# Splitting the last output block into two column halves across the combine matmuls, the output arithmetic and the stores

A Trainium2 kernel in raw Bass, reviewed for correctness before it was run.

## The reference

~~~python
import numpy as np
import jax
import jax.numpy as jnp
def _softmax(x, axis=-1):
    return jax.nn.softmax(x, axis=axis)
def _gelu(x):
    return jax.nn.gelu(x, approximate=True)
def _silu(x):
    return jax.nn.silu(x)
def _sigmoid(x):
    return jax.nn.sigmoid(x)
def _layernorm(x, axis=-1, eps=1e-05):
    m = jnp.mean(x, axis=axis, keepdims=True)
    v = jnp.var(x, axis=axis, keepdims=True)
    return (x - m) / jnp.sqrt(v + eps)
def _scatter_add(tgt, idx, src, axis=0):
    return tgt.at[idx].add(src)
def _segment_sum(src, seg, n):
    return jax.ops.segment_sum(src, seg, n)
kernel_name = 'mk_gnn_preln_d1_gnn_r32_7f1e64'
def setup_inputs(seed: int=0):
    np.random.seed(seed)
    _w = jnp.asarray
    def _rec_inputs():
        import jax
        import jax.numpy as jnp
        _gk = jax.random.key(seed)
        x = -0.0003929 + 0.9999 * jax.random.normal(jax.random.fold_in(_gk, 1), (512, 1024), jnp.float32)
        _s = jax.random.randint(jax.random.fold_in(_gk, 2), (4096,), 0, 512, jnp.int32)
        _d = jax.random.randint(jax.random.fold_in(_gk, 3), (4096,), 0, 512, jnp.int32)
        _loop = jnp.arange(512, dtype=jnp.int32)
        src = jnp.concatenate([_s, _d, _loop])
        dst = jnp.concatenate([_d, _s, _loop])
        _o = jnp.argsort(dst, stable=True)
        src = src[_o]
        dst = dst[_o]
        return (x, src, dst)
    x, src, dst = _rec_inputs()
    def _L0_gnn_setup():
        import jax, jax.numpy as jnp
        import numpy as np
        NH, NO = (128, 384)
        N = NH + NO
        E_HH, E_OO, E_HO = (256, 1280, 512)
        E = E_HH + E_OO + E_HO
        D = 1024
        key = jax.random.key(seed)
        ks = jax.random.split(key, 12)
        w = lambda k, s: jax.random.normal(k, s, jnp.float32) * 0.02
        return {'n_f': jax.random.normal(ks[0], (N, D), jnp.float32), 'W_hh': w(ks[1], (2 * D, D)), 'b_hh': jnp.zeros((D,), jnp.float32), 'W_oo': w(ks[2], (2 * D, D)), 'b_oo': jnp.zeros((D,), jnp.float32), 'W_ho': w(ks[3], (2 * D, D)), 'b_ho': jnp.zeros((D,), jnp.float32), 'W_a': w(ks[4], (D, 1)), 'b_a': jnp.zeros((1,), jnp.float32), 'W_hn': w(ks[5], (2 * D, D)), 'b_hn': jnp.zeros((D,), jnp.float32), 'W_on': w(ks[6], (2 * D, D)), 'b_on': jnp.zeros((D,), jnp.float32), 'edge_src': jax.random.randint(ks[7], (E,), 0, N, jnp.int32), 'edge_dst': jax.random.randint(ks[8], (E,), 0, N, jnp.int32)}
    _L0_gnn_all = _L0_gnn_setup()
    _L0_gnn_in = {k: v for k, v in _L0_gnn_all.items() if k in ('W_hh', 'b_hh', 'W_oo', 'b_oo', 'W_ho', 'b_ho', 'W_a', 'b_a', 'W_hn', 'b_hn', 'W_on', 'b_on')}
    del _L0_gnn_all
    return {'x': x, 'src': src, 'dst': dst, 'L0_gnn_W_hh': _L0_gnn_in['W_hh'], 'L0_gnn_b_hh': _L0_gnn_in['b_hh'], 'L0_gnn_W_oo': _L0_gnn_in['W_oo'], 'L0_gnn_b_oo': _L0_gnn_in['b_oo'], 'L0_gnn_W_ho': _L0_gnn_in['W_ho'], 'L0_gnn_b_ho': _L0_gnn_in['b_ho'], 'L0_gnn_W_a': _L0_gnn_in['W_a'], 'L0_gnn_b_a': _L0_gnn_in['b_a'], 'L0_gnn_W_hn': _L0_gnn_in['W_hn'], 'L0_gnn_b_hn': _L0_gnn_in['b_hn'], 'L0_gnn_W_on': _L0_gnn_in['W_on'], 'L0_gnn_b_on': _L0_gnn_in['b_on']}
def reference(x, src, dst, L0_gnn_W_hh, L0_gnn_b_hh, L0_gnn_W_oo, L0_gnn_b_oo, L0_gnn_W_ho, L0_gnn_b_ho, L0_gnn_W_a, L0_gnn_b_a, L0_gnn_W_hn, L0_gnn_b_hn, L0_gnn_W_on, L0_gnn_b_on):
    import jax
    import jax.numpy as jnp
    def _L0_gnn_ref(n_f, W_hh, b_hh, W_oo, b_oo, W_ho, b_ho, W_a, b_a, W_hn, b_hn, W_on, b_on, edge_src, edge_dst):
        import jax, jax.numpy as jnp
        import numpy as np
        NH, NO = (128, 384)
        N = NH + NO
        E_HH, E_OO, E_HO = (256, 1280, 512)
        E = E_HH + E_OO + E_HO
        D = 1024
        feat = jnp.concatenate([n_f[edge_src], n_f[edge_dst]], axis=1)
        e_hh = jax.nn.relu(feat[:E_HH] @ W_hh + b_hh)
        e_oo = jax.nn.relu(feat[E_HH:E_HH + E_OO] @ W_oo + b_oo)
        e_ho = jax.nn.relu(feat[E_HH + E_OO:] @ W_ho + b_ho)
        e_f = jnp.concatenate([e_hh, e_oo, e_ho], axis=0)
        logit = (e_f @ W_a + b_a)[:, 0]
        m = jax.lax.stop_gradient(jax.ops.segment_max(logit, edge_dst, num_segments=N))
        ex = jnp.exp(logit - m[edge_dst])
        den = jax.ops.segment_sum(ex, edge_dst, num_segments=N)
        alpha = ex / den[edge_dst]
        z_f = jax.ops.segment_sum(alpha[:, None] * n_f[edge_src], edge_dst, num_segments=N)
        nf2 = jnp.concatenate([n_f, z_f], axis=1)
        h_new = jax.nn.relu(nf2[:NH] @ W_hn + b_hn)
        o_new = jax.nn.relu(nf2[NH:] @ W_on + b_on)
        return jnp.concatenate([h_new, o_new], axis=0)
    h = jnp.maximum(_layernorm(x, axis=-1), 0.0)
    x = x + _L0_gnn_ref(h, L0_gnn_W_hh, L0_gnn_b_hh, L0_gnn_W_oo, L0_gnn_b_oo, L0_gnn_W_ho, L0_gnn_b_ho, L0_gnn_W_a, L0_gnn_b_a, L0_gnn_W_hn, L0_gnn_b_hn, L0_gnn_W_on, L0_gnn_b_on, src, dst)
    return x
_drawn_inputs = setup_inputs
def setup_inputs(seed=0):
    import zlib
    import numpy as np
    out = dict(_drawn_inputs(seed))
    spreads = {'L0_gnn_b_hh': (0.0, 2.0),
     'L0_gnn_b_oo': (0.0, 2.0),
     'L0_gnn_b_ho': (0.0, 0.8),
     'L0_gnn_b_hn': (0.0, 0.1),
     'L0_gnn_b_on': (0.0, 0.1)}
    factors = {'L0_gnn_W_hh': 8.0, 'L0_gnn_W_oo': 8.0, 'L0_gnn_W_ho': 6.667, 'L0_gnn_W_a': 6.285}
    for name, (base, spread) in spreads.items():
        noise = np.random.default_rng([zlib.crc32(name.encode()), seed]).standard_normal(out[name].shape)
        drawn = base * np.exp(spread * noise) if base else spread * noise
        out[name] = jnp.asarray(drawn.astype(out[name].dtype))
    for name, factor in factors.items():
        out[name] = (out[name] * factor).astype(out[name].dtype)
    return out
~~~

## The kernel before

This version passed the check below.

Parts that the change does not touch are left out, as marked.

~~~python
import concourse.bass as bass
from concourse import mybir
from contextlib import ExitStack
P = 128
N, D = 512, 1024
NB = N // P
KT = D // P
HALF = 512
NHALF = D // HALF
E_HH, E_OO = 256, 1280
E_HO = 8704 - E_HH - E_OO
T_HH, T_OO, T_HO = E_HH // P, E_OO // P, E_HO // P
T_ALL = T_HO + T_OO + T_HH
T_NODE = T_HO + T_OO
KC = 4
PH_HO, PH_OO, PH_HH, PH_TOP, PH_G = 0, 8, 16, 24, 32
PARTS = (tuple(range(T_HO // 2)), tuple(range(T_HO, T_NODE)), tuple(range(T_HO // 2, T_HO)), tuple(range(T_NODE, T_ALL)))
PART_BANKS = (4, 0, 2, 0)
HH_BANKS = (2, 4)
TOP_PAIRS = ((1, 0), (2, 1))
G_PAIRS = ((0, 2), (1, 0))
PART_ENDS = (14, 19, 33, 34)
COUNTED = sum(PARTS, ())
HOTS = 16
STEPS = 12
CHUNKS = 40
RAW = 4
SPLIT = 3
PH_Z = 36
TR_BANK = (4, 5, 4, 5)
ORDER = (0, 1, 2, 3)
OUTS = ((1, 0, 0), (1, 1, 1), (0, 0, 6), (2, 0, 2), (2, 1, 3), (0, 1, 7), (3, 0, 0), (3, 1, 1))
EXPS = (2, 6, 8, 10)
LATE_EXPS = (4, 12, 14, 16)
Q_EVACS = (1, 2, 6, 7, 8)
Q_STORES = (0, 16, 80, 96, 112)
P_STORES = (32, 32, 64, 64)
Q_ENDS = (6, 8, 14, 16)
SLOTS = 5
HO_RUNS = (0, 12, 23, 34, 45)
OO_RUNS = (0, 3, 6, 8)
OO_SLOTS = (1, 2, 3, 0)
LAG = 4
FINE = 50
AHEAD = tuple(range(SLOTS, SLOTS + 12))
HH_STEPS = (49, 51)
UNCHANGED = 1024.0
PACK = 4096
EMPTY = -3.0e38
TINY = 1.0e-30
EPS = 1e-5
UNSPLIT = (*range(PH_HH, PH_TOP), *range(PH_TOP, PH_G, 2), *range(PH_Z, CHUNKS))
IN_PARTS = tuple(c for c in range(CHUNKS) if c not in UNSPLIT)
def order(c):
    return IN_PARTS.index(c)
def upper(c):
    return (order(c) + 1) % SPLIT
def column(n):
    if n < T_HO:
        return HO_RUNS[n % SLOTS] + n // SLOTS
    n -= T_HO
    return T_HO + OO_RUNS[n % 4] + n // 4
SLOT_OF = [n % SLOTS if n < T_HO else OO_SLOTS[(n - T_HO) % 4] for n in range(T_NODE)]
VISIT = [SLOT_OF[:n].count(SLOT_OF[n]) for n in range(T_NODE)]
P_VISIT = [sum(SLOT_OF[m] == SLOT_OF[n] and m not in AHEAD for m in range(n)) for n in range(T_NODE)]
def done_before(n):
    return max(m for m in range(n) if SLOT_OF[m] == SLOT_OF[n]) + 1
def build(nc, x, src, dst, w_chunks, biases, w_a, b_a, out):
    f32, f32r, bf16, f16 = mybir.dt.float32, mybir.dt.float32r, mybir.dt.bfloat16, mybir.dt.float16
    i32, i16 = mybir.dt.int32, mybir.dt.int16
    ALU = mybir.AluOpType
    ACT = mybir.ActivationFunctionType
    AX = mybir.AxisListType
    def dram(name, shape):
        return nc.dram_tensor(name, shape, f32, kind="Internal").ap()
# ... lines 76 to 79 left out
    with ExitStack() as ctx:
        def sb(name, shape, dt):
            return ctx.enter_context(nc.sbuf_tensor(name, shape, dt))
        def shared(*specs):
            got = []
            for spec in specs[:-1]:
                with nc.sbuf_tensor(*spec) as t:
                    got.append(t)
            return got + [sb(*specs[-1])]
        def sem(name):
            return ctx.enter_context(nc.semaphore(name))
        x_place, h_t = shared(("x_place", [P, 2, NHALF, NB, HALF], f32), ("h_t", [P, 2, KT, N], f32r))
        x_again = x_place[:, 1]
        g_raw, raw = shared(("g_raw", [P, RAW, KC, HALF], f32r), ("raw", [P, RAW, KC, HALF], f32))
        z_parts, step_rows, w_hi = shared(("z_parts", [P, 6, D], f32), ("step_rows", [P, STEPS, 2, N], bf16),
                                          ("w_hi", [P, SPLIT, KC, HALF], f32r))
        w_lo = g_raw
        gath = sb("gath", [P, 2, SLOTS, D], f32)
        feat, partial = shared(("feat", [P, 2 * KT, E_HH], f32), ("partial", [P, NB, D], f32))
        count_rows, g_on_left, h_sb = shared(("count_rows", [P, NB, 4, N], bf16),
                                                      ("g_on_left", [P, 2, NB, HALF], f32r),
                                                      ("h_sb", [P, NB, D], f32))
        sums_buf, att_t, stage = shared(("sums_buf", [P, 2, 2, 2, N], i32), ("att_t", [P, 2, NB, N], f32r),
                                        ("stage", [P, 2, NB, HALF], f32))
        rows = count_rows.rearrange("p b s n -> p (b s n)")
        row_dst = rows.rearrange("p (g j m) -> p g j m", g=HOTS, j=2)
# ... lines 106 to 113 left out
        early_p = [*(feat[:, 4 * a:4 * a + 4].rearrange("p k e -> p (k e)") for a in range(4)), *(quarters[:, a] for a in range(3))]
        g_on_right, bias, bias_parts = shared(("g_on_right", [P, NB, HALF], f32r), ("bias", [P, 2, D], f32),
                                              ("bias_parts", [P, 2, D], f32r))
        h_block = bias[:, 0].rearrange("p (k n) -> p k n", n=P)
# ... lines 118 to 122 left out
        row_of = sb("row_of", [8, 6], f32)
        g_split = [(g_on_left[:, 0], g_on_left[:, 1]), (g_on_right[:, :], h_t[:, 0, 0:NB])]
        z_sb = z_parts[:, 2 * upper(PH_Z - 2)]
        z_t = z_parts[:, 2 * upper(PH_Z - 1)].rearrange("p (k n) -> p k n", n=P)
# ... lines 127 to 162 left out
        bank = [ctx.enter_context(nc.psum_tensor(f"bank{i}", [P, HALF], f32)) for i in range(6)]
        wa_places = ctx.enter_context(nc.psum_tensor("wa_places", [P, NHALF, HALF], f32))
# ... lines 165 to 169 left out
        def g_bank(q, b):
            return bank[2 * G_PAIRS[q][b // 2] + b % 2]
        def row_bank(k):
            return bank[(4, 2)[k // (KT // 2)] + k % 2]
        s_x = [sem(f"x_landed{b}") for b in range(NB)]
        s_idx, s_const, s_bias, s_tabs = sem("indices_landed"), sem("constants_landed"), sem("bias_landed"), sem("pair_tables_cleared")
# ... lines 176 to 202 left out
        s_hrows, s_z, s_zev, s_ztr, s_ztev = sem("h_rows_reloaded"), sem("z_ready"), sem("z_evacuated"), sem("z_transposed"), sem("z_t_ready")
        s_fin, s_out, s_stored = sem("product_ready"), sem("out_ready"), sem("out_stored")
        s_dve = sem("vector_step")
        block = ctx.enter_context(nc.Block())
# ... lines 207 to 209 left out
        def _(sp):
# ... lines 211 to 250 left out
            sp.dma_start(tab_sb[0], pair_tab["ho"].rearrange("(b p n) o -> p b (n o)", p=P, n=N)).then_inc(s_tab[0], 16)
            sp.wait_ge(s_scat[1], 16 * (T_HO // 2))
            for a in range(2):
                sp.dma_start(ho_odd[a], pair_tab["ho_odd"].rearrange("(b p n) o -> p b (n o)", p=P, n=N)[:, 2 * a:2 * a + 2]
                             ).then_inc(s_tab[0], 16)
            sp.wait_ge(s_logit, max(AHEAD) + 1)
            sp.dma_start(early_rows[:, :, :], blocks(h_dram)[:, 0:3]).then_inc(s_hrows, 16)
            sp.wait_ge(s_wused, PH_Z - 2)
            sp.dma_start(h_last, blocks(h_dram)[:, 3]).then_inc(s_hrows, 16)
            def load_block(odd, n):
                b = ORDER[n]
                sp.dma_start((tab_sb[1], oo_odd)[odd][:, b],
                             pair_tab[("oo", "oo_odd")[odd]].rearrange("(b p n) o -> b p (n o)", p=P, n=N)[b]
                             ).then_inc(s_block[odd][b], 16)
            sp.wait_ge(s_scat[2], 16 * (T_OO // 2))
            sp.wait_ge(s_logit, T_NODE - 1)
            load_block(0, 0)
            load_block(0, 1)
            sp.wait_ge(s_scat[3], 16 * (T_OO // 2))
            sp.wait_ge(s_logit, T_NODE)
            load_block(1, 0)
            load_block(1, 1)
            for n in range(2, NB):
                load_block(0, n)
                load_block(1, n)
            sp.wait_ge(s_wused, PH_Z)
            load(PH_Z)
            load(PH_Z + 1)
            for half in range(NHALF):
                sp.dma_start(x_again[:, half], blocks(x)[:, :, half * HALF:(half + 1) * HALF]).then_inc(s_xre, 16)
            load(PH_Z + 2)
            load(PH_Z + 3)
            for n, (b, half, _) in enumerate(OUTS):
                sp.wait_ge(s_out, n + 1)
                sp.dma_start(out[b * P:(b + 1) * P, half * HALF:(half + 1) * HALF],
                             partial[:, b, half * HALF:(half + 1) * HALF]).then_inc(s_stored, 16)
            sp.wait_ge(s_stored, 16 * NB * NHALF)
        @block.scalar
        def _(act):
            act.wait_ge(s_warm, 1)
            nc.scalar.activation(warm[:, :], warm[:, :], ACT.Sqrt)
            def std(b):
                act.wait_ge(s_var, b + 1)
                nc.scalar.activation(rstd[:, 1, b:b + 1], rstd[:, 0, b:b + 1], ACT.Sqrt).then_inc(s_std, 1)
            def split_hi(c, parts=(0, 1)):
                act.wait_ge(s_raw[c % RAW], 16 * (c // RAW + 1))
                if c >= SPLIT:
                    act.wait_ge(s_wused, IN_PARTS[order(c) - SPLIT] + 1)
                for n in parts:
                    k = slice(n * KC // 2, (n + 1) * KC // 2)
                    nc.scalar.activation(w_hi[:, upper(c), k], raw[:, c % RAW, k], ACT.Copy).then_inc(s_whi, 1)
            for b in range(NB):
                if b % 2 == 0:
                    std(b)
                    std(b + 1)
                if b == 2:
                    split_hi(0, (0,))
                act.wait_ge(s_norm, b // 2 + 1)
                nc.scalar.activation(h_sb[:, b], x_sb[:, b], ACT.Relu, bias=rstd[:, 3, b:b + 1],
                                     scale=rstd[:, 2, b:b + 1]).then_inc(s_h, 1)
            def transposed_hi(first):
                for k in range(first, first + KT // 2):
                    act.wait_ge(s_tr, k + 1)
                    nc.scalar.activation(h_t[:, 0, k], bank[k][:, :], ACT.Copy).then_inc(s_thi, 1)
            transposed_hi(0)
            split_hi(0, (1,))
            transposed_hi(KT // 2)
            act.sem_inc(s_qev, 1)
            def store_half(kind, table, half):
                act.dma_start(blocks(node_tab[kind][table])[:, :, half * HALF:(half + 1) * HALF], stage[:, half]
                              ).then_inc((s_pst, s_qst)[table], 16)
            def store_p(n, kind):
                act.wait_ge(s_pev, n + 2)
                store_half(kind, 0, n % 2)
            def copy_wa():
                act.wait_ge(s_const, 32)
                act.wait_ge(s_tlo, KT)
                for half in range(NHALF):
                    i = nc.scalar.activation(wa_places[:, half], wa[:, half * HALF:(half + 1) * HALF], ACT.Copy)
                i.then_inc(s_wa, 1)
            def evacuate_q(n, kind):
# ... lines 332 to 338 left out
            def evacuate_q_right():
                act.wait_ge(s_pst, P_STORES[1])
                for b in range(NB):
                    act.wait_ge(s_qright, b + 1)
                    nc.scalar.activation(stage[:, 1, b], phase_bank(3, b)[:, :], ACT.Copy).then_inc(s_qev, 1)
                    act.wait_ge(s_qev, Q_EVACS[1] + b + 1)
                    act.dma_start(blocks(node_tab["ho"][1])[:, b, HALF:D], stage[:, 1, b]).then_inc(s_qst, 16)
                    if b == NB - 2:
                        split_hi(9)
# ... lines 348 to 376 left out
            def evacuate_sums(n):
# ... lines 378 to 381 left out
                for b in range(2):
                    i = nc.scalar.activation(step_sums[:, n % 2, b], bank[PART_BANKS[n] + b][:, :], ACT.Copy)
                i.then_inc(s_cev, 1)
            def features(first):
# ... lines 386 to 457 left out
            def upper_att(n):
                act.wait_ge(s_attr, n + 1)
                nc.scalar.activation(att_hi[:, ORDER[n]] if n else att_0, bank[TR_BANK[n]][:, :], ACT.Copy).then_inc(s_athi, 1)
            def evacuate_z(half):
                act.wait_ge(s_z, half + 1)
                nc.scalar.activation(z_sb[:, half * HALF:(half + 1) * HALF], bank[6 + half][:, :], ACT.Copy).then_inc(s_zev, 1)
            def evacuate_z_t(part):
                act.wait_ge(s_ztr, part + 1)
                nc.scalar.activation(z_t[:, part * NB:(part + 1) * NB].rearrange("p k n -> p (k n)"), bank[6 + part][:, :],
                                     ACT.Copy).then_inc(s_ztev, 1)
# ... lines 468 to 484 left out
        def _(dve):
# ... lines 486 to 490 left out
            def variance(b):
# ... lines 492 to 495 left out
                step(nc.vector.bn_aggr(mv[:, b], stats[:, b]))
                nc.vector.tensor_scalar(rstd[:, 0, b:b + 1], mv[:, b, 1:2], EPS, None, ALU.add).then_inc(s_var, 1)
            for b in range(0, NB, 2):
                pair = slice(b, b + 2)
# ... lines 500 to 546 left out
            nc.vector.scalar_tensor_tensor(out=pair_hh[:, :], in0=f_dst[:, T_NODE:T_ALL], scalar=float(N),
                                           in1=f_src[:, T_NODE:T_ALL], op0=ALU.mult, op1=ALU.add).then_inc(s_index, 1)
            def evacuate_p(n):
                dve.wait_ge(s_wused, 2 * n + 2)
# ... lines 551 to 553 left out
            def edges(n):
# ... lines 555 to 568 left out
                nc.vector.scalar_tensor_tensor(out=p, in0=p, scalar=0.0, in1=wa_places.rearrange("p a d -> p (a d)"), op0=ALU.max, op1=ALU.mult,
                                               accum_out=logit[:, at:at + 1]).then_inc(s_logit, 1)
            split_lo(2)
            odd, flip = row_of[:, 4:5], row_of[:, 5:6]
# ... lines 573 to 579 left out
            nc.vector.scalar_tensor_tensor(out=bias_rows, in0=bias_rows.bitcast(f32), scalar=flip, in1=bias_raw,
                                           op0=ALU.mult, op1=ALU.add).then_inc(s_brow, 1)
            split_lo(3)
            dve.wait_ge(s_bias, 16)
# ... lines 584 to 631 left out
            def weigh_hh(half):
# ... lines 633 to 641 left out
                if half:
                    nc.vector.tensor_tensor(logit_hh[:, :], logit_half[:, 0], logit_half[:, 1], ALU.add).then_inc(s_hhlog, 1)
            def sum_h_block():
                dve.wait_ge(s_logit, max(AHEAD) + 1)
                nc.vector.tensor_tensor(h_block, h_t[:, 0, :, 0:P].bitcast(f32), h_t[:, 1, :, 0:P].bitcast(f32), ALU.add
                                        ).then_inc(s_hblock, 1)
# ... lines 648 to 662 left out
            def peak_ho():
# ... lines 664 to 670 left out
                step(nc.vector.tensor_scalar(minus_m, m1, ba[:, 0:1], None, ALU.add))
                nc.vector.tensor_scalar(bias1, minus_m, -1.0, ba[:, 0:1], ALU.mult, ALU.add).then_inc(s_peak, 1)
            dve.wait_ge(s_iota, 1)
            dve.wait_ge(s_tr, KT)
            def weigh_exps(n, pieces=(0, 1)):
# ... lines 676 to 680 left out
                if 1 in pieces:
                    step(nc.vector.tensor_tensor(tab_sb[2][:, b], tab_sb[2][:, b], counts[:, 2, b], ALU.mult))
                    nc.vector.tensor_tensor(tab_sb[0][:, b], tab_sb[0][:, b], tab_sb[2][:, b], ALU.add).then_inc(s_wexp, 1)
            dve.wait_ge(s_hd, 16)
            dve.wait_ge(s_wa, 1)
# ... lines 686 to 755 left out
            def late_peak(b):
                at = slice(b, b + 1)
                dve.wait_ge(s_block[0][b], 16)
                dve.wait_ge(s_block[1][b], 16)
                step(nc.vector.tensor_tensor(tab_sb[1][:, b], tab_sb[1][:, b], oo_odd[:, b], ALU.max))
                step(nc.vector.tensor_reduce(pk_ho[:, at], tab_sb[1][:, b], AX.X, ALU.max))
                step(nc.vector.scalar_tensor_tensor(out=minus_m[:, at], in0=pk_ho[:, at], scalar=-1.0, in1=minus_m1[:, at],
                                                    op0=ALU.mult, op1=ALU.min))
                nc.vector.scalar_tensor_tensor(out=bias2[:, at], in0=minus_m[:, at], scalar=ba[:, 0:1], in1=ba[:, 0:1],
                                               op0=ALU.subtract, op1=ALU.add).then_inc(s_peak, 1)
            def lower_att(n):
                b = ORDER[n]
                dve.wait_ge(s_athi, n + 1)
                nc.vector.tensor_tensor(att_lo[:, b], bank[TR_BANK[n]][:, :], att_hi[:, b].bitcast(f32), ALU.subtract
                                        ).then_inc(s_atlo, 1)
            def attention(n):
                b = ORDER[n]
                dve.wait_ge(s_exp, LATE_EXPS[n])
                step(nc.vector.tensor_tensor(tab_sb[1][:, b], tab_sb[1][:, b], counts[:, 1, b], ALU.mult))
                dve.wait_ge(s_wexp, n + 1)
                nc.vector.scalar_tensor_tensor(out=att[:, b], in0=tab_sb[0][:, b], scalar=drop_exp[:, b:b + 1],
                                               in1=tab_sb[1][:, b], op0=ALU.mult, op1=ALU.add,
                                               accum_out=den[:, 0, b:b + 1]).then_inc(s_att, 1)
            late_peak(ORDER[0])
            weigh_exps(0)
            attention(0)
            g_lo(1)
            weigh_exps(1)
            late_peak(ORDER[1])
            weigh_exps(2, (0,))
            attention(1)
            late_peak(ORDER[2])
            lower_att(1)
            weigh_exps(2, (1,))
            attention(2)
            weigh_exps(3)
            late_peak(ORDER[3])
            lower_att(2)
            attention(3)
            lower_att(3)
            dve.wait_ge(s_att, NB)
            step(nc.vector.tensor_scalar(den[:, 0], den[:, 0], TINY, None, ALU.max))
            step(nc.vector.reciprocal(den[:, 1], den[:, 0]))
            dve.wait_ge(s_xre, 32)
            for n, (b, half, at) in enumerate(OUTS):
                cols = slice(half * HALF, (half + 1) * HALF)
                dve.wait_ge(s_fin, n + 1)
                step(nc.vector.scalar_tensor_tensor(out=partial[:, b, cols], in0=bank[at][:, :],
                                                    scalar=den[:, 1, b:b + 1], in1=partial[:, b, cols],
                                                    op0=ALU.mult, op1=ALU.add))
                nc.vector.scalar_tensor_tensor(out=partial[:, b, cols], in0=partial[:, b, cols], scalar=0.0,
                                               in1=x_again[:, half, b], op0=ALU.max, op1=ALU.add).then_inc(s_out, 1)
        @block.tensor
        def _(pe):
            def products(to, hi, lo, c, k, first, last):
                w_high, w_low = w_hi[:, upper(c), k], w_lo[:, c % RAW, k]
                nc.tensor.matmul(to, hi, w_high, start=first, stop=False)
                nc.tensor.matmul(to, hi, w_low, start=False, stop=False)
                return nc.tensor.matmul(to, lo, w_high, start=False, stop=last)
            pe.wait_ge(s_iota, 1)
            def transpose_h(b, first, n):
                pe.wait_ge(s_h, b + 1)
                for k in range(first, first + n):
                    i = nc.tensor.transpose(bank[k][:, b * P:(b + 1) * P], h_sb[:, b, k * P:(k + 1) * P], ident[:, :])
                    if b == NB - 1:
                        i.then_inc(s_tr, 1)
            transpose_h(0, 0, KT)
            transpose_h(1, 0, KT)
            for first in (0, KT // 2):
                transpose_h(2, first, KT // 2)
                transpose_h(3, first, KT // 2)
            def add_bias(to, n, half):
                nc.tensor.matmul(to, pick[:, n], bias_parts[:, 1, half * HALF:(half + 1) * HALF], start=True, stop=False)
            def weights(chunk, k):
                if k % (KC // 2) == 0:
                    pe.wait_ge(s_wlo, 2 * order(chunk) + (k // (KC // 2) + 1))
            def right_products():
                for b in range(NB):
                    if b == 2:
                        pe.wait_ge(s_qev, Q_EVACS[1])
                    for j in range(2):
                        for k in range(KC):
                            kk = KC * j + k
                            if b == 0:
                                weights(6 + j, k)
# ... lines 841 to 854 left out
            def node_products(base, n):
                half = n % 2
                phase = n + 4 * (base == PH_OO)
                for j in range(2):
                    c = base + 2 * n + j
                    for pair in range(2):
                        if (j, pair) == (0, 1):
                            second_pair(phase)
                        for k in range(KC):
                            kk = KC * j + k
                            weights(c, k)
                            for b in (2 * pair, 2 * pair + 1):
                                to = phase_bank(phase, b)[:, :]
                                if phase == 0 and (b == 2 * pair or b > kk):
                                    pe.wait_ge(s_tlo, max(kk, b) + 1)
                                biased = base == PH_OO and n < 2
                                if biased and kk == 0:
# ... lines 872 to 888 left out
            def transpose_rows(first):
                for k in range(first, first + 2):
                    for j in range(2):
                        side, kk = divmod(2 * k + j, KT)
                        for e in range(T_HH):
                            i = nc.tensor.transpose(row_bank(k)[:, (2 * j + e) * P:(2 * j + e + 1) * P],
                                                    hh_rows[2 * side + e][:, kk * P:(kk + 1) * P], ident[:, :])
                    i.then_inc(s_tr, 1)
# ... lines 897 to 902 left out
            def count_group():
                g = counted[0]
                counted[0] += 1
                part = next(n for n in range(4) if g < PART_ENDS[n])
                first = PART_ENDS[part - 1] if part else 0
                if g == first and part == 0:
                    pe.wait_ge(s_qev, Q_EVACS[4])
                if g == first and part == 2:
                    pe.wait_ge(s_hhhalf, 1)
                if g == first and part == 3:
                    pe.wait_ge(s_cev, 2)
                pe.wait_ge(s_one, g + 1)
                pe.wait_ge(s_steps, g + 1)
                for j in range(2):
                    for b in range(2):
                        i = nc.tensor.matmul(bank[PART_BANKS[part] + b][:, :], row_dst[:, g % HOTS, j, b * P:(b + 1) * P],
                                             row_src(g)[:, j], start=(g, j) == (first, 0),
                                             stop=(g, j) == (PART_ENDS[part] - 1, 1))
                i.then_inc(s_oused, 1)
            pe.wait_ge(s_brow, 1)
# ... lines 923 to 927 left out
            pe.wait_ge(s_feat, KT)
            for half in range(NHALF):
                if half:
                    pe.wait_ge(s_cev, 1)
                for j in range(4):
                    c = PH_HH + 4 * half + j
                    pe.wait_ge(s_raw[c % RAW], 16 * (c // RAW + 1))
                    for k in range(KC):
                        kk = KC * j + k
                        for e in range(T_HH):
                            if kk == 0:
                                add_bias(bank[HH_BANKS[half] + e][:, :], 1, half)
                            m = nc.tensor.matmul(bank[HH_BANKS[half] + e][:, :], feat[:, kk, e * P:(e + 1) * P],
                                                 raw[:, c % RAW, k], start=False, stop=kk == 2 * KT - 1)
                        if k == KC - 1:
                            m.then_inc(s_wused, 1)
                        count_group()
                        if half and kk in (5, 10):
                            count_group()
            for half in range(NHALF):
                if half:
                    pe.wait_ge(s_hhhalf, 2)
# ... lines 950 to 952 left out
                for j in range(4):
                    c = PH_TOP + 4 * half + j
                    if j % 2 == 0:
                        pe.wait_ge(s_raw[c % RAW], 16 * (c // RAW + 1))
                        for k in range(KC):
                            kk = KC * (j // 2) + k
                            if kk == 0:
                                add_bias(top_bank(half, 0)[:, :], 2, half)
                            m = nc.tensor.matmul(top_bank(half, 0)[:, :], h_block[:, kk], raw[:, c % RAW, k],
                                                 start=False, stop=kk == KT - 1)
                    else:
                        for pair in ((1,), (2, 3)):
# ... lines 965 to 969 left out
                            for k in range(KC):
                                kk = KC * (j // 2) + k
                                weights(c, k)
                                for b in pair:
                                    if kk == 0:
                                        add_bias(top_bank(half, b)[:, :], 3, half)
                                    m = products(top_bank(half, b)[:, :], h_t[:, 0, kk, b * P:(b + 1) * P],
                                                 h_t[:, 1, kk, b * P:(b + 1) * P], c, k, False, kk == KT - 1)
                    m.then_inc(s_wused, 1)
            def g_products(q, j, pair):
# ... lines 980 to 989 left out
            g_products(0, 0, 1)
            g_products(0, 1, 0)
            g_products(0, 1, 1)
            g_products(1, 0, 0)
            g_products(1, 1, 0)
            pe.wait_ge(s_glo, 1)
            g_products(1, 0, 1)
            g_products(1, 1, 1)
            def stay_awake(n):
                for _ in range(n):
                    nc.tensor.matmul(bank[4][:, :], pick[:, 0], pick[:, :, :].rearrange("p a m -> p (a m)"), start=True, stop=True)
            def transpose_att(n):
                pe.wait_ge(s_att, n + 1)
                if n == 2:
                    pe.wait_ge(s_athi, 1)
                if n == 3:
                    pe.wait_ge(s_atlo, 1)
                for a in range(NB):
                    i = nc.tensor.transpose(bank[TR_BANK[n]][:, a * P:(a + 1) * P], att[:, ORDER[n], a * P:(a + 1) * P],
                                            ident[:, :])
                i.then_inc(s_attr, 1)
            def z_products(half):
                for a in range(NB):
                    i = nc.tensor.matmul(bank[6 + half][:, :], att_0[:, a * P:(a + 1) * P],
                                         h_rows[a][:, half * HALF:(half + 1) * HALF], start=a == 0, stop=a == NB - 1)
                i.then_inc(s_z, 1)
            def transpose_z(part):
                for k in range(NB):
                    kk = NB * part + k
                    i = nc.tensor.transpose(bank[6 + part][:, k * P:(k + 1) * P], z_sb[:, kk * P:(kk + 1) * P], ident[:, :])
                i.then_inc(s_ztr, 1)
            def combine(n, half):
                b, _, at = OUTS[n]
                for a in range(NB):
                    hi, lo = att_hi[:, b, a * P:(a + 1) * P], att_lo[:, b, a * P:(a + 1) * P]
                    nc.tensor.matmul(bank[at][:, :], hi, g_split[half][0][:, a], start=a == 0, stop=False)
                    nc.tensor.matmul(bank[at][:, :], hi, g_split[half][1][:, a], start=False, stop=False)
                    i = nc.tensor.matmul(bank[at][:, :], lo, g_split[half][0][:, a], start=False, stop=a == NB - 1)
                i.then_inc(s_fin, 1)
            def h_node_products(half):
                for j in range(2):
                    c = PH_Z + 2 * half + j
                    pe.wait_ge(s_raw[c % RAW], 16 * (c // RAW + 1))
                    for k in range(KC):
                        kk = KC * j + k
                        i = nc.tensor.matmul(bank[6 + half][:, :], z_t[:, kk], raw[:, c % RAW, k],
                                             start=kk == 0, stop=kk == KT - 1)
                i.then_inc(s_fin, 1)
            pe.wait_ge(s_glo, 1)
            stay_awake(8)
            pe.wait_ge(s_logit, T_NODE)
            stay_awake(8)
            pe.wait_ge(s_peak, 1)
            stay_awake(8)
            pe.wait_ge(s_peak, 2)
            stay_awake(8)
            transpose_att(0)
            pe.wait_ge(s_hrows, 32)
            pe.wait_ge(s_athi, 1)
            z_products(0)
            z_products(1)
            transpose_att(1)
            pe.wait_ge(s_zev, 2)
            transpose_z(0)
            transpose_z(1)
            pe.wait_ge(s_atlo, 1)
            pe.wait_ge(s_glo, 2)
            combine(0, 0)
            combine(1, 1)
            transpose_att(2)
            pe.wait_ge(s_ztev, 2)
            h_node_products(0)
            transpose_att(3)
            pe.wait_ge(s_atlo, 2)
            combine(3, 0)
            combine(4, 1)
            h_node_products(1)
            pe.wait_ge(s_atlo, 3)
            pe.wait_ge(s_out, 2)
            combine(6, 0)
            combine(7, 1)
        @block.gpsimd
        def _(pool):
            nc.gpsimd.memset(warm[:, :], 1.0).then_inc(s_warm, 1)
            nc.gpsimd.memset(pick[:, :, :].bitcast(f32), 0.0).then_inc(s_zero, 1)
            nc.gpsimd.memset(bias_parts[:, 1].bitcast(f32), 0.0).then_inc(s_zero, 1)
            nc.gpsimd.memset(empty, EMPTY).then_inc(s_empty, 1)
            nc.gpsimd.memset(ident[:, :], 0.0)
            nc.gpsimd.iota(node_row[:, :], [[1, N]], base=0, channel_multiplier=0,
                           allow_small_or_imprecise_dtypes=True).then_inc(s_node, 1)
            pool.wait_ge(s_node, 1)
            nc.gpsimd.affine_select(out=ident[:, :], in_=ident[:, :], compare_op=ALU.not_equal, fill=1.0, base=0,
                                    pattern=[[-1, P]], channel_multiplier=1).then_inc(s_iota, 1)
            pool.wait_ge(s_index, 1)
            pool.wait_ge(s_hd, 16)
            pool.wait_ge(s_tr, KT)
            for side, nodes in ((0, i_src), (1, i_dst)):
                for e in range(T_HH):
                    at = T_NODE + e
                    nc.gpsimd.indirect_dma_start(hh_rows[2 * side + e], None, h_dram[:, :],
                                                 bass.IndirectOffsetOnAxis(ap=nodes[:, at:at + 1], axis=0)
                                                 ).then_inc(s_hh_rows, 16)
            def p_rows(n):
                kind, slot, at = "ho" if n < T_HO else "oo", SLOT_OF[n], column(n)
                nc.gpsimd.indirect_dma_start(edge_p[:, slot], None, node_tab[kind][0][:, :],
                                             bass.IndirectOffsetOnAxis(ap=i_src[:, at:at + 1], axis=0)
                                             ).then_inc(s_prow[slot], 16)
            def q_rows(n):
                kind, slot, at = "ho" if n < T_HO else "oo", SLOT_OF[n], column(n)
                nc.gpsimd.indirect_dma_start(edge_q[:, slot], None, node_tab[kind][1][:, :],
                                             bass.IndirectOffsetOnAxis(ap=q_index[:, at:at + 1], axis=0),
                                             bounds_check=N - 1, oob_is_err=False).then_inc(s_qrow[slot], 16)
            def scatter(n):
                at = column(n)
                side = 0 if n < T_HO else 2
                kind, table = (("ho", "ho_odd", "oo", "oo_odd")[side + n % 2], side + n % 2)
                landed = (n if n < T_HO else n - T_HO) // 2
                pool.wait_ge(s_logit, n + 1)
                if landed:
                    pool.wait_ge(s_scat[table], 16 * landed)
                nc.gpsimd.indirect_dma_start(pair_tab[kind][:, :], bass.IndirectOffsetOnAxis(ap=cell[:, at:at + 1], axis=0),
                                             logit[:, at:at + 1], None).then_inc(s_scat[table], 16)
            pool.wait_ge(s_tabs, 80)
            pool.wait_ge(s_norm, 2)
# ... lines 1114 to 1117 left out
            for n in AHEAD:
                at = column(n)
                if n == AHEAD[-1]:
                    pool.wait_ge(s_wa, 1)
                nc.gpsimd.indirect_dma_start(early_p[AHEAD.index(n)], None, node_tab["ho"][0][:, :],
                                             bass.IndirectOffsetOnAxis(ap=i_src[:, at:at + 1], axis=0)
                                             ).then_inc(s_early[AHEAD.index(n)], 16)
            pool.wait_ge(s_qst, Q_STORES[2])
# ... lines 1126 to 1146 left out
def kernel(x, src, dst, L0_gnn_W_hh, L0_gnn_b_hh, L0_gnn_W_oo, L0_gnn_b_oo, L0_gnn_W_ho, L0_gnn_b_ho,
# ... lines 1148 to 1151 left out
    def chunks(w, first, n, half):
        w = np.asarray(w).reshape(2 * KT, P, NHALF, HALF)[first:first + n * KC, :, half]
        return w.reshape(n, KC, P, HALF).transpose(0, 2, 1, 3)
    order = [chunks(w, k, 2, half) for w in (L0_gnn_W_ho, L0_gnn_W_oo) for k in (0, KT) for half in range(NHALF)]
    order += [chunks(L0_gnn_W_hh, 0, 4, half) for half in range(NHALF)]
    order += [chunks(w, k, 1, half) for half in range(NHALF) for k in (0, KC) for w in (L0_gnn_W_hn, L0_gnn_W_on)]
    order += [chunks(w, KT, 2, half) for w in (L0_gnn_W_on, L0_gnn_W_hn) for half in range(NHALF)]
    arrays = {
        "x": np.ascontiguousarray(x), "src": np.ascontiguousarray(src), "dst": np.ascontiguousarray(dst),
# ... lines 1161 to 1164 left out
    }
    nc = bacc.Bacc("TRN2", target_bir_lowering=False, num_devices=1, dynamic_dma_scratch_size=4096)
    args = [nc.dram_tensor(name, a.shape, mybir.dt.from_np(a.dtype), kind="ExternalInput").ap()
            for name, a in arrays.items()]
    out = nc.dram_tensor("out", (N, D), mybir.dt.float32, kind="ExternalOutput").ap()
# ... lines 1170 to 1172 left out
~~~

## The change

The change shortens the tail of the kernel. The last of the eight output pieces, block 3 right half, becomes two entries of `OUTS`, each covering 256 of the 512 columns as listed in a new `PARTS` table. TensorE finishes and signals the first 256 columns, so VectorE can scale, clamp, add the residual and let SP store them while TensorE computes the other 256. The loops on SP and VectorE and the `combine` function take their column ranges from `PARTS`, and the final store wait counts `len(OUTS)`.

~~~diff
--- before.py
+++ after.py
@@ -28,9 +28,10 @@
 SPLIT = 3
 PH_Z = 36
 TR_BANK = (4, 5, 4, 5)
 ORDER = (0, 1, 2, 3)
-OUTS = ((1, 0, 0), (1, 1, 1), (0, 0, 6), (2, 0, 2), (2, 1, 3), (0, 1, 7), (3, 0, 0), (3, 1, 1))
+OUTS = ((1, 0, 0), (1, 1, 1), (0, 0, 6), (2, 0, 2), (2, 1, 3), (0, 1, 7), (3, 0, 0), (3, 1, 1), (3, 1, 1))
+PARTS = (*((0, HALF),) * 7, (0, HALF // 2), (HALF // 2, HALF))
 EXPS = (2, 6, 8, 10)
 LATE_EXPS = (4, 12, 14, 16)
 Q_EVACS = (1, 2, 6, 7, 8)
 Q_STORES = (0, 16, 80, 96, 112)
@@ -280,12 +281,12 @@
                 sp.dma_start(x_again[:, half], blocks(x)[:, :, half * HALF:(half + 1) * HALF]).then_inc(s_xre, 16)
             load(PH_Z + 2)
             load(PH_Z + 3)
             for n, (b, half, _) in enumerate(OUTS):
+                cols = slice(half * HALF + PARTS[n][0], half * HALF + PARTS[n][1])
                 sp.wait_ge(s_out, n + 1)
-                sp.dma_start(out[b * P:(b + 1) * P, half * HALF:(half + 1) * HALF],
-                             partial[:, b, half * HALF:(half + 1) * HALF]).then_inc(s_stored, 16)
-            sp.wait_ge(s_stored, 16 * NB * NHALF)
+                sp.dma_start(out[b * P:(b + 1) * P, cols], partial[:, b, cols]).then_inc(s_stored, 16)
+            sp.wait_ge(s_stored, 16 * len(OUTS))
         @block.scalar
         def _(act):
             act.wait_ge(s_warm, 1)
             nc.scalar.activation(warm[:, :], warm[:, :], ACT.Sqrt)
@@ -797,15 +798,16 @@
             step(nc.vector.tensor_scalar(den[:, 0], den[:, 0], TINY, None, ALU.max))
             step(nc.vector.reciprocal(den[:, 1], den[:, 0]))
             dve.wait_ge(s_xre, 32)
             for n, (b, half, at) in enumerate(OUTS):
-                cols = slice(half * HALF, (half + 1) * HALF)
+                part = slice(*PARTS[n])
+                cols = slice(half * HALF + part.start, half * HALF + part.stop)
                 dve.wait_ge(s_fin, n + 1)
-                step(nc.vector.scalar_tensor_tensor(out=partial[:, b, cols], in0=bank[at][:, :],
+                step(nc.vector.scalar_tensor_tensor(out=partial[:, b, cols], in0=bank[at][:, part],
                                                     scalar=den[:, 1, b:b + 1], in1=partial[:, b, cols],
                                                     op0=ALU.mult, op1=ALU.add))
                 nc.vector.scalar_tensor_tensor(out=partial[:, b, cols], in0=partial[:, b, cols], scalar=0.0,
-                                               in1=x_again[:, half, b], op0=ALU.max, op1=ALU.add).then_inc(s_out, 1)
+                                               in1=x_again[:, half, b, part], op0=ALU.max, op1=ALU.add).then_inc(s_out, 1)
         @block.tensor
         def _(pe):
             def products(to, hi, lo, c, k, first, last):
                 w_high, w_low = w_hi[:, upper(c), k], w_lo[:, c % RAW, k]
@@ -1019,13 +1021,14 @@
                     i = nc.tensor.transpose(bank[6 + part][:, k * P:(k + 1) * P], z_sb[:, kk * P:(kk + 1) * P], ident[:, :])
                 i.then_inc(s_ztr, 1)
             def combine(n, half):
                 b, _, at = OUTS[n]
+                part = slice(*PARTS[n])
                 for a in range(NB):
                     hi, lo = att_hi[:, b, a * P:(a + 1) * P], att_lo[:, b, a * P:(a + 1) * P]
-                    nc.tensor.matmul(bank[at][:, :], hi, g_split[half][0][:, a], start=a == 0, stop=False)
-                    nc.tensor.matmul(bank[at][:, :], hi, g_split[half][1][:, a], start=False, stop=False)
-                    i = nc.tensor.matmul(bank[at][:, :], lo, g_split[half][0][:, a], start=False, stop=a == NB - 1)
+                    nc.tensor.matmul(bank[at][:, part], hi, g_split[half][0][:, a, part], start=a == 0, stop=False)
+                    nc.tensor.matmul(bank[at][:, part], hi, g_split[half][1][:, a, part], start=False, stop=False)
+                    i = nc.tensor.matmul(bank[at][:, part], lo, g_split[half][0][:, a, part], start=False, stop=a == NB - 1)
                 i.then_inc(s_fin, 1)
             def h_node_products(half):
                 for j in range(2):
                     c = PH_Z + 2 * half + j
@@ -1067,8 +1070,9 @@
             pe.wait_ge(s_atlo, 3)
             pe.wait_ge(s_out, 2)
             combine(6, 0)
             combine(7, 1)
+            combine(8, 1)
         @block.gpsimd
         def _(pool):
             nc.gpsimd.memset(warm[:, :], 1.0).then_inc(s_warm, 1)
             nc.gpsimd.memset(pick[:, :, :].bitcast(f32), 0.0).then_inc(s_zero, 1)
~~~

## The check

The check is the build for the chip, then a run in the instruction-level simulator with its race detector on. The run must end, and the outputs must be finite and agree with the reference within bounds. The ways it can end:

A. it passes
B. a data race: two accesses to the same memory (SBUF, PSUM or DRAM) that nothing orders, a PSUM bank conflict among them
C. a semaphore race: a wait that different increments can meet, or an increment or clear that is not ordered with a wait and can change what the wait sees
D. deadlock or hang: instructions wait on each other for ever, whether the build finds the cycle, the simulator stops, or the run times out
E. NaN or inf turns up in an output or on the way
F. wrong values: finite, but they differ from the reference by more than the check allows
G. a read of memory that was never written or still holds another tile's data, or an access out of bounds
H. the build refuses the kernel: no space, an operand or instruction that the hardware rules do not allow, or a check of the builder such as low-precision accumulation
I. the chip stops the program with an error

## The review, before the run

**PSUM bank 1, the last two pieces.** `OUTS[7]` and `OUTS[8]` are both `(3, 1, 1)`, so `combine(7, 1)` writes `bank[1][:, 0:256]` and `combine(8, 1)` writes `bank[1][:, 256:512]`. Each bank tensor is `[P, HALF]` f32, which is 2 KiB per partition, so the two column ranges share one physical bank on all four quadrants.

The last matmul of `combine(7, 1)` does `i.then_inc(s_fin, 1)`, which brings `s_fin` to 8. VectorE's trip n=7 passes `dve.wait_ge(s_fin, n + 1)` and reads `bank[at][:, part]`, which is bank 1 columns 0:256. TensorE goes straight on to `combine(8, 1)`; no wait stands between the two calls. The last wait on that side is `pe.wait_ge(s_out, 2)`, before `combine(6, 0)`. It covers only the first use of banks 0 and 1, by outputs 0 and 1.

Nothing therefore orders VectorE's read of bank 1 against twelve TensorE writes into bank 1. The bytes are disjoint, but the Trainium skill's PSUM page says that two engines on the same bank and quadrant collide even at disjoint columns, and that such accesses must be ordered by bank.

The overlap in time is also real. Twelve 256-column matmuls take over 1 µs at about 107 ns each. The VectorE read takes roughly (120 + 256) / 0.96 ≈ 390 ns and can start as soon as `s_fin` reaches 8. VectorE may first be finishing output 6, which is about 1.3 µs of work. That work overlaps `combine(7, 1)`, so the read still lands near the start of `combine(8, 1)`.

Before the change every group at the tail had its own bank, or waited for the bank's reader. Examples are `pe.wait_ge(s_out, 2)`, and the `s_athi` and `s_atlo` waits in `transpose_att`. This is the first place where one bank is read and written at once.

**Written bits.** The `start=a == 0` of `combine(8, 1)` clears the bits of the whole bank but not its data. The group of piece 7 is closed by then, so its values stay. In-order matmuls make this harmless numerically.

**The name `PARTS`.** It is already the tuple of tile ranges, and the new line rebinds it. `COUNTED = sum(PARTS, ())` runs earlier in the module and keeps the old value. In the shown code, `count_group` uses `PART_ENDS` and `PART_BANKS`, and `IN_PARTS` is a separate name. Only an unshown use inside `build` would break, and none is visible.

**Counts.**
- `s_fin` gets nine increments, from combine 0, 1, h-node 0, combine 3, 4, h-node 1, combine 6, 7, 8. This matches the order of `OUTS`, and VectorE waits for 1 to 9.
- `s_out` gets nine increments and SP waits for 1 to 9.
- `s_stored` gets 9 × 16 = 144, and the final wait is `16 * len(OUTS)` = 144.
- No deadlock follows. TensorE waits for `s_out` 2, which of `s_fin` needs only 1 and 2.

**Indices.** `PARTS` has 7 + 2 = 9 entries. For n=7 `cols` is 512:768 and for n=8 it is 768:1024, together the right half of block 3. `x_again[:, half, b, part]` is `[P, 256]`. Both members of `g_split[1]` are `[P, 4, 512]`, so `[:, a, part]` is valid. The `h_node_products` pieces, n=2 and 5, keep full ranges.

**SBUF and DRAM.** The first `partial` write and the in-place second operation are separated by `step`. The store of piece 7 reads columns 512:768 while VectorE writes 768:1024, which is disjoint. The two DRAM stores are disjoint too.

**Numerics.** Each output element keeps the same products in the same order.

The place that deserves least trust is bank 1 between `combine(7, 1)` and `combine(8, 1)`. Moving the ninth piece to a free bank, or making TensorE wait for VectorE's read, would close it.

A 0.27, B 0.64, C 0.01, D 0.01, E 0.01, F 0.02, G 0.02, H 0.02, I 0.00
Forecast: B

## The result

The version failed with a data race.

~~~text
PsumBankConflict: PSUM bank conflict (core 0): DVE READ(bank1) and the earlier PE WRITE(bank1) both use PSUM bank 1, partitions 0-31, and nothing orders them: the earlier instruction is PE instruction #1568 and engine DVE is only synchronized with PE instructions through #1556. Two engines may not access one 2048-byte PSUM bank within the same 32-partition quadrant at the same time, reads included and whether or not their bytes overlap (here partitions 0-127 on PE and 0-127 on DVE): the bank is one single-ported RAM per partition and the hardware does not arbitrate. On trn2 the NEFF runs to completion and NRT reports TRAINIUM_NC_ERROR_TYPE_PSUM_COLLISION (NRT_EXEC_COMPLETED_WITH_ERR, code 1004), a colliding read can return corrupted data and a colliding Activation or DVE write is mostly dropped; measured for every pairing of a PE write, an Activation read or write and a DVE read or write in one block, clean across quadrants and across banks. Order the two with a semaphore wait, or put them on different banks. (neuron-cc's scheduler fences such pairs, in a pass concourse does not run; Tile serializes the accesses to each PSUM bank.)
Prior Instruction I-3489 :  PE Matmult out=[dt.float32@bank1_set+256:[[512, 128], [1, 256]]] in=[dt.float32r@g_on_right_set+1792:[[2048, 128], [1, 256]], dt.float32r@att_t_set+1920:[[4096, 128], [1, 128]]] start_tensor_calc=False stop_tensor_calc=True tile_size=(128, 128) tile_position=(0, 0)  update:S[product_ready]++1
Current Instruction I-1662 : DVE TensorScalarPtr wait:S[product_ready]>=8 out=[dt.float32@partial_set+3584:[[4096, 128], [1, 256]]] in=[dt.float32@bank1_set:[[512, 128], [1, 256]], dt.float32@den_set+7:[[8, 128], [1, 1]], dt.float32@partial_set+3584:[[4096, 128], [1, 256]]] op0=AluOpType.mult reverse0=False op1=AluOpType.add reverse1=False apply_transpose=False is_tensor_scalar_addr=False is_scalar_tensor_tensor=True is_tensor_tensor_scan=False negate_second_output=False  update:S[vector_step]++1
~~~

## The repair

A later version passed the same check. Against the failing version:

~~~diff
--- before.py
+++ after.py
@@ -23,19 +23,19 @@
 COUNTED = sum(PARTS, ())
 HOTS = 16
 STEPS = 12
 CHUNKS = 40
 RAW = 4
 SPLIT = 3
 PH_Z = 36
 TR_BANK = (4, 5, 4, 5)
 ORDER = (0, 1, 2, 3)
-OUTS = ((1, 0, 0), (1, 1, 1), (0, 0, 6), (2, 0, 2), (2, 1, 3), (0, 1, 7), (3, 0, 0), (3, 1, 1), (3, 1, 1))
+OUTS = ((1, 0, 0), (1, 1, 1), (0, 0, 6), (2, 0, 2), (2, 1, 3), (0, 1, 7), (3, 0, 0), (3, 1, 1), (3, 1, 4))
 PARTS = (*((0, HALF),) * 7, (0, HALF // 2), (HALF // 2, HALF))
 EXPS = (2, 6, 8, 10)
 LATE_EXPS = (4, 12, 14, 16)
 Q_EVACS = (1, 2, 6, 7, 8)
 Q_STORES = (0, 16, 80, 96, 112)
 P_STORES = (32, 32, 64, 64)
 Q_ENDS = (6, 8, 14, 16)
 SLOTS = 5
 HO_RUNS = (0, 12, 23, 34, 45)
~~~

## Why

The cause is the pair of entries at the end of the new table, `(3, 1, 1), (3, 1, 1)`, together with the calls `combine(7, 1)` and `combine(8, 1)`, which have no wait between them. The third field of an `OUTS` entry is the bank. Both pieces of block 3's right half therefore accumulate in `bank[1]`, the first in columns 0:256 and the second in 256:512. `bank1` is `[P, HALF]` in f32, 2048 bytes per partition, so the two column ranges are one physical bank on all four quadrants.

The order that exists is this. The last matmul of `combine(7, 1)` raises `s_fin` to 8, by increments from pieces 0 to 7 in turn. VectorE's trip n=7 waits for `s_fin` of at least 8, then reads `bank[at][:, part]`. That orders the read after `combine(7, 1)`. Nothing orders it against `combine(8, 1)`, which TensorE issues at once. TensorE's last wait on VectorE's output reads is `pe.wait_ge(s_out, 2)`, before `combine(6, 0)`, and it covers only pieces 0 and 1.

The message fits piece by piece.
- The read waits for `S[product_ready]>=8` and writes `partial_set+3584`, which is 3 × 1024 + 512: block 3, right half. It is trip n=7.
- The earlier write goes to `bank1_set+256`, reads `g_on_right_set+1792` (3 × 512 + 256, so a=3 and columns from 256), and increments `product_ready`. It is the last matmul of `combine(8, 1)`.
- VectorE is synchronized with TensorE through #1556, and the write is #1568. The distance of 12 is `NB` × 3, the matmuls of one `combine`.

The bytes do not overlap. The read covers columns 0:256 and the write 256:512. The rule is about the bank, so disjoint columns do not help.

The repair changes one number: the last entry becomes `(3, 1, 4)`. `combine` and VectorE's loop both take the bank from `OUTS`, so the ninth piece is now written to and read from bank 4. While VectorE reads bank 1 in trip n=7, any TensorE write still to come goes to bank 4. After `combine(7, 1)` TensorE does not touch bank 1 again.

Bank 4 is free by then. Its preceding user is `transpose_att(2)`, since `TR_BANK` is `(4, 5, 4, 5)`. ScalarE reads that result in `upper_att(2)`, and VectorE in `lower_att(2)` after `dve.wait_ge(s_athi, n + 1)`. `lower_att` runs for n = 1, 2, 3 on VectorE, so `pe.wait_ge(s_atlo, 3)`, which stands before `combine(6, 0)`, covers both readers. The `stay_awake` matmuls on bank 4 are TensorE's own and come earlier.

This cures the fault rather than silencing the check: the two engines no longer share a bank, and the overlap the split was made for remains possible. A wait such as `pe.wait_ge(s_out, 8)` before `combine(8, 1)` would also order the pair, but TensorE would then stand still until VectorE had finished piece 7 (not run).

The `PARTS` ranges, the column slices, the call `combine(8, 1)` and `16 * len(OUTS)` did not have to change. They stay as they were in the version that passed.

The message gives no times. It does not settle how long the two accesses overlap, or whether the values of piece 7 would have been wrong in this run.

## On a chip

Yes, it can do harm whenever the unordered read and writes meet in time: the PSUM page of the Trainium skill reports that a TensorE write and a VectorE read on one bank and quadrant raise `PSUM_COLLISION` even at disjoint columns, and that the colliding read mostly returns wrong data. The run would then end with status 1004, and part of columns 512:768 of output block 3, which come from bank 1 columns 0:256, could be corrupt. This rests on that page and on the tool message; no chip run of this kernel is shown.

## The review in hindsight

The review was right, and the deciding step was its first section. It noticed that both entries name bank 1, traced `s_fin` to 8 for VectorE's read, and then looked for a wait in the other direction between `combine(7, 1)` and `combine(8, 1)`. It found that the last one, `pe.wait_ge(s_out, 2)`, covers only the first use of banks 0 and 1. It also named the remedy that was used, moving the ninth piece to a free bank, though it did not say which bank was free.

One statement goes further than the evidence: "The overlap in time is also real." It rests on estimated durations that place the read "near the start of `combine(8, 1)`". The message records the last of the twelve writes, #1568, as earlier than the read, and gives no times. The forecast did not need this step, because the detector objects to the missing order alone.

## What to carry to other kernels

When one accumulation group is split into column pieces so that another engine can drain the first piece early, check which bank each piece lands in. Disjoint columns of one 2 KiB bank still conflict, so each piece needs its own bank or a wait that holds the next write until the read is done. Check both directions: the semaphore that releases the reader does not stop the writer from going on. Before giving a piece another bank, find that bank's last readers and the wait that covers them.
